# A change to a kernel

A Trainium2 kernel in raw Bass. Each change is traced through the code before it is run; then its result is given, and at the end why.

## The inputs

From the reference program:

~~~python
kernel_name = 'mk_conv_attn_hybrid_d4_conv_nchw512_r4_17d616'
~~~

The reference program's inputs, by name, type and shape:

~~~text
x: float32 [8, 128, 16, 16]
L0_conv_Wb: float32 [16, 128]
L0_conv_Wc: float32 [16, 128]
L0_conv_Wd: float32 [128, 128]
L0_conv_gamma: float32 [1]
L1_conv_W_qkv: float32 [384, 128]
L1_conv_b_qkv: float32 [384]
L1_conv_W_proj: float32 [128, 128]
L1_conv_b_proj: float32 [128]
L2_ffn_Wg: float32 [128, 8]
L2_ffn_W1: float32 [8, 128, 512]
L2_ffn_b1: float32 [8, 512]
L2_ffn_W2: float32 [8, 512, 128]
L2_ffn_b2: float32 [8, 128]
L3_attn_rope_cos: float32 [512, 16]
L3_attn_rope_sin: float32 [512, 16]
L3_attn_W_q: float32 [128, 128]
L3_attn_W_k: float32 [128, 128]
L3_attn_W_v: float32 [128, 128]
L3_attn_W_o: float32 [128, 128]
L3_attn_q_norm_w: float32 [16]
L3_attn_k_norm_w: float32 [16]
L3_ffn_router: float32 [128, 8]
L3_ffn_shared_gate: float32 [128, 64]
L3_ffn_shared_up: float32 [128, 64]
L3_ffn_shared_down: float32 [64, 128]
L3_ffn_W_gate: float32 [8, 128, 64]
L3_ffn_W_up: float32 [8, 128, 64]
L3_ffn_W_down: float32 [8, 64, 128]
~~~

## The kernel

This version passes the check below. Parts that the changes do not touch are left out, as marked.

~~~python
from contextlib import ExitStack
import concourse.bass as bass
from concourse import mybir
from concourse.alu_op_type import AluOpType as ALU
F32 = mybir.dt.float32
BF16 = mybir.dt.bfloat16
I32 = mybir.dt.int32
U32 = mybir.dt.uint32
ACT = mybir.ActivationFunctionType
AX = mybir.AxisListType
P = 128
IMAGES = 8
N = 256
TOKENS = IMAGES * N
GROUPS = 4
W = TOKENS // GROUPS
TILES = W // P
PAIR = W // N
NT = N // P
HEADS, HD = 8, 16
SLOTS = 4
TURNED = 2 * SLOTS
ROWS = HD + 1
EXPERTS = 8
FF = 512
FT = EXPERTS * FF // P
EH = 64
# ... lines 28 to 51 stand in the diff
    with ExitStack() as ctx:
        def sb(name, shape, dt=F32):
# ... lines 54 to 64 stand in the diff
        XN_T = sb("XN_T", [P, TOKENS])
        R_C = sb("R_C", [P, TOKENS])
        ident = sb("ident", [P, P])
        ones = sb("ones", [P, P])
        identb = sb("identb", [P, P], BF16)
# ... lines 70 to 90 left out
        Wo3 = sb("Wo3", [P, P])
# ... lines 92 to 95 left out
        router = sb("router", [P, EXPERTS])
        Wgate = sb("Wgate", [P, EXPERTS, EH])
        Wup = sb("Wup", [P, EXPERTS, EH])
        Wdown = sb("Wdown", [P, 4, P])
        Sgate = sb("Sgate", [P, EH])
        Sup = sb("Sup", [P, EH])
        Sdown = sb("Sdown", [EH, P])
        rows_f = sb("rows_f", [3 * EXPERTS, EXPERTS, EH])
        iota_i = sb("iota_i", [P, EXPERTS], I32)
        iota8 = sb("iota8", [P, EXPERTS])
        expert_rows = sb("expert_rows", [3 * EXPERTS, EXPERTS * EH], BF16)
# ... lines 107 to 113 left out
        shift = sb("shift", [P, TILES])
# ... lines 115 to 119 left out
        mv = sb("mv", [P, TILES, 2])
# ... lines 121 to 125 left out
        var = sb("var", [P, 2 * TILES * 2 * HEADS])
        rstd = sb("rstd", [P, 2 * TILES * 2 * HEADS])
        ntmp = sb("ntmp", [P, 2 * TILES * 2 * HEADS])
        top2 = sb("top2", [P, TOKENS // P, 8])
# ... lines 130 to 140 stand in the diff
                for k in range(RSQRT):
                    newton_step(on, link, k, y, v, t)
                return
            newton_step(on, link, 0, y, v, t)
            for _ in range(3):
                link(on.tensor_tensor(t, y, y, ALU.mult))
                link(on.tensor_tensor(t, t, v, ALU.mult))
                link(on.tensor_scalar(t, t, -0.5, 1.5, ALU.mult, ALU.add))
                link(on.tensor_tensor(y, t, y, ALU.mult))
# ... lines 150 to 167 left out
        s_wcT, s_wck, s_wp, s_wT, s_wk, s_b2 = (local(n) for n in (
            "conv_weights_turned", "conv_weights_kept", "bias_rows_placed", "weights_turned", "weights_kept", "b2_steps"))
# ... lines 170 to 172 left out
        s_ri, s_rg, s_r, s_rT, s_rTk = (local("l0_" + n) for n in ("rinv", "rinv_gamma", "r", "rT", "rT_kept"))
        s_st, s_mv, s_sq, s_gm, s_gmk = (local("l0_" + n) for n in ("stats", "moments", "squares", "group_moments", "group_moments_kept"))
        s_rs, s_xn, s_link, s_w3 = local("l0_rstd"), local("l0_xn"), local("l0_pool_steps"), local("rope_steps")
        p_m, a_m, d_m = local("l1_projected"), local("l1_q_stored"), local("l1_kv_stored")
        PARTS = 3
# ... lines 178 to 188 left out
        PREP = tuple((k, kind, half) for k in range(GROUPS) for kind, half in ((0, 0), (1, 0), (0, 1), (1, 1), (2, 0)))
        PREP_BANK = (B_L1,) * 8 + (0, 6, 2, 3) * 3
        PREP_TURN = tuple(L_PREP + 2 * (m // MADE) + (m % MADE) // 3 for m in range(len(PREP)))
        FIRST_PREPS = 11
# ... lines 193 to 581 left out
        UNITS = IMAGES * HEADS
        BURSTS = UNITS // 2
        HALVES = IMAGES * 2
        RING_S, RING_T = 3, 2
        AT_T, AT_MT, AT_PV = 3, 2, 5
        WARM = 4
        AT_OT, AT_ON, AT_Y, AT_XN, AT_XT = 8, 9, 11, 15, 17
        class LateGroups:
            PARTS = tuple(range(FIRST_PREPS, len(PREP)))
            AT = (0, 0, 1, 1, 3, 5, 6, 7, 8)
            BANK = (3, 4, 5, 3) + (5,) * 5
            DRIVE = {2: 2, 3: 1}
            LAST_GROUP = GROUPS - 1
            def __init__(self):
                self.s_made, self.s_kept, self.s_kept_v = sem("l1_late_made"), sem("l1_late_kept"), sem("l1_late_v_kept")
                self.s_steps, self.s_rs, self.s_xn = sem("l1_late_steps"), sem("l1_late_rstd"), sem("l1_late_xn")
# ... lines 598 to 603 left out
            def pe(self, pe, s):
                if s == AT_T:
                    for b in (RING_S, RING_S + 1):
                        self.wait_kept(pe, [i for i in range(len(self.PARTS)) if self.BANK[i] == b and self.AT[i] < AT_T][-1])
# ... lines 608 to 641 left out
            def dve(self, dve, s):
                for i, m in enumerate(self.PARTS):
                    k, kind, half = PREP[m]
                    if self.AT[i] == s and kind == 2:
                        dve.wait_ge(self.s_made, i + 1)
                        nc.vector.tensor_tensor(vall[:, k * TILES:(k + 1) * TILES, :, 0:HD],
                                                bank[self.BANK[i]][:, :].rearrange("p (t h d) -> p t h d", t=TILES, d=HD),
                                                bv_all[:, None, :].rearrange("p o (h d) -> p o h d", d=HD).broadcast_to([P, TILES, HEADS, HD]),
                                                ALU.add).then_inc(self.s_kept_v, 1)
            def pool(self, pool):
# ... lines 652 to 658 stand in the diff
            s_y, s_r, s_mv, s_rs, s_xn, s_xT, s_done = (sem(name + n) for n in ("_y", "_r", "_moments", "_rstd", "_xn", "_xnT", "_done"))
            s_link, s_link_p, s_zero6 = sem(name + "_steps"), sem(name + "_pool_steps"), sem(name + "_rows_zero")
            s_warm = sem(name + "_array_driven")
            width = 2 * (KEYS if windowed else N)
            def image_at(s, lag):
                n = (s - lag) // 4
                return n if (s - lag) % 4 == 0 and 0 <= n < IMAGES else None
# ... lines 666 to 672 stand in the diff
                def _(pe):
                    def operands(u):
                        image, half, j = u // HEADS, u % HEADS // SLOTS, u % SLOTS
                        at = slice(image * N, (image + 1) * N)
                        return half, 32 * j, at
                    def scores(u, t):
                        half, row, at = operands(u)
# ... lines 680 to 735 left out
                    def values(g):
# ... lines 737 to 742 left out
                        for kt in range(NT):
                            for j in range(SLOTS):
# ... lines 745 to 747 left out
                                if not windowed:
                                    ins = nc.tensor.matmul(to, v, E[:, kt * N:(kt + 1) * N], start=(kt == 0), stop=(kt == NT - 1),
                                                           skip_group_check=True)
                                elif kt == 0:
                                    ins = nc.tensor.matmul(to[:, 0:KEYS], v, E[:, 0:KEYS], start=True, stop=False, skip_group_check=True)
                                else:
                                    ins = nc.tensor.matmul(to[:, P:N], v, E[:, KEYS + WIN:2 * KEYS], start=False, stop=True,
                                                           skip_group_check=True)
                        ins.then_inc(s_PV, 1)
# ... lines 757 to 763 stand in the diff
                            for t in range(NT):
                                ins = nc.tensor.transpose(bank[7][:, t * P:(t + 1) * P],
                                                          XN_T[:, n * N + t * P:n * N + (t + 1) * P], ident[:, :])
                            ins.then_inc(s_xT, 1)
# ... lines 768 to 805 left out
                        if (n := image_at(s, AT_Y)) is not None:
                            pe.wait_ge(s_oTs, n + 1)
                            pe.wait_ge(s_sh, min(2 * n + 5, HALVES))
                            for t in range(NT):
# ... lines 810 to 815 stand in the diff
                        if late is not None and s >= 1:
                            late.act(act, s - 1)
                        if (n := image_at(s, AT_OT)) is not None:
                            act.wait_ge(s_PV, 2 * n + 2)
# ... lines 820 to 829 stand in the diff
                                ins = nc.scalar.activation(XN_T[:, a:a + P], R[:, a:a + P], ACT.Identity,
                                                           bias=shift[:, c:c + 1], scale=rstd[:, c:c + 1])
                            ins.then_inc(s_xn, 1)
                        for u in (2 * (s - AT_T), 2 * (s - AT_T) + 1):
                            if 0 <= u < UNITS:
                                act.wait_ge(s_T, u + 1)
                                if u >= TURNED:
                                    act.wait_ge(s_PV, (u - TURNED) // SLOTS + 1)
                                nc.scalar.activation(ET_all[:, u % TURNED, 0:width], bank[RING_S + u % RING_T][:, 0:width],
                                                     ACT.Exp).then_inc(s_E, 1)
                        if (n := image_at(s, AT_ON)) is not None:
                            act.wait_ge(s_oT, n + 1)
# ... lines 842 to 850 stand in the diff
                        if g >= 2:
                            dve.wait_ge(s_MT, g - 1)
                        nc.vector.tensor_reduce(shiftpad[:, g % 2, :, u % SLOTS, HD],
                                                bank[u % RING_S][:, 0:width].rearrange("p (t k) -> p t k", t=NT),
                                                AX.X, ALU.max, negate=True).then_inc(s_nm, 1)
                    for s in range(LAST):
# ... lines 857 to 879 left out
                        if (n := image_at(s, AT_Y)) is not None:
# ... lines 881 to 883 left out
                            nc.vector.tensor_tensor(R[:, at], bank[7][:, 0:N], R[:, at], ALU.add).then_inc(s_r, 1)
                            dve.wait_ge(s_r, n + 1)
                            if n >= PAIR:
                                dve.wait_ge(s_rs, n - 1)
                            for t in range(NT):
                                ins = nc.vector.bn_stats(stats[:, c + t, :], R[:, n * N + t * P:n * N + (t + 1) * P])
                            link(ins)
# ... lines 891 to 902 stand in the diff
                            pool.wait_ge(s_xn, n - 1)
                        link(nc.gpsimd.tensor_scalar(var[:, a:a + NT], mv[:, a:a + NT, 1], 1e-5, None, ALU.add))
                        rsqrt(nc.gpsimd, link, a, NT, fused=False)
                        link(nc.gpsimd.tensor_tensor(shift[:, a:a + NT], mv[:, a:a + NT, 0], rstd[:, a:a + NT], ALU.mult))
                        nc.gpsimd.tensor_scalar(shift[:, a:a + NT], shift[:, a:a + NT], -1.0, None, ALU.mult).then_inc(s_rs, 1)
        attention("l1", False, Wp1, Qp1, Kp1, LateGroups())
        layer1.close()
        QK3 = ctx.enter_context(nc.sbuf_tensor("QK3", [P, 4, TOKENS], F32))
        layer2 = ctx.enter_context(ExitStack())
        def sb2(name, shape, dt=F32):
            return layer2.enter_context(nc.sbuf_tensor(name, shape, dt))
# ... lines 914 to 917 left out
        ALL = TOKENS // P
        s_S, s_nm, s_E, s_ET, s_ETs, s_O = (sem("l2_" + n) for n in ("scores", "negmax", "exp", "ET", "ET_stored", "O"))
        s_r, s_st, s_mv, s_rs, s_xn, s_xT, s_done = (sem("l2_" + n) for n in (
            "r", "stats", "moments", "rstd", "xn", "xnT", "done"))
        s_lg, s_gap, s_e, s_p, s_pb, s_pbs = (sem("l2_" + n) for n in (
# ... lines 923 to 928 stand in the diff
            def _(pe):
# ... lines 930 to 935 stand in the diff
                            a = s * N + t * P
                            ins = nc.tensor.matmul(bank[s % 2][:, t * N:(t + 1) * N], XN_C[:, a:a + P], XN_C[:, s * N:(s + 1) * N],
                                                   start=True, stop=True)
                        ins.then_inc(s_S, 1)
                    if 0 <= (n := s - L_XT) < IMAGES:
                        pe.wait_ge(s_xn, n + 1)
# ... lines 942 to 957 left out
                    if 0 <= (n := s - L_ET) < IMAGES:
# ... lines 959 to 961 left out
                        for t in range(NT):
                            for kt in range(NT):
# ... lines 964 to 969 stand in the diff
                            ins = nc.tensor.matmul(bank[7][:, t * EXPERTS:(t + 1) * EXPERTS], XN_C[:, t * P:(t + 1) * P], Wg[:, :],
                                                   start=True, stop=True)
                        ins.then_inc(s_lg, 1)
# ... lines 973 to 981 left out
            def _(act):
                for s in range(TURNS):
                    if 0 <= (n := s - L_XN) < IMAGES:
                        act.wait_ge(s_rs, n // PAIR + 1)
                        if n >= PAIR:
                            act.wait_ge(s_xT, n - 1)
                        for t in range(n % PAIR * NT, (n % PAIR + 1) * NT):
                            a = n // PAIR * W + t * P
                            ins = nc.scalar.activation(xn_s[:, t * P:(t + 1) * P], R[:, a:a + P], ACT.Identity,
                                                       bias=shift[:, t:t + 1], scale=rstd[:, t:t + 1])
                        ins.then_inc(s_xn, 1)
                    if s < IMAGES:
                        act.wait_ge(s_nm, s + 1)
                        if s >= 2:
                            act.wait_ge(s_ET, s - 1)
                            act.wait_ge(s_ri, s - 1)
                        for t in range(NT):
# ... lines 999 to 1004 stand in the diff
                act.wait_ge(s_gap, 1)
                nc.scalar.activation(gate[:, 1, :], gate[:, 0, :], ACT.Exp).then_inc(s_e, 1)
                for k in range(4):
                    act.wait_ge(s_pb, k + 1)
                    nc.scalar.copy(PB[:, k // 2, k % 2 * W:(k % 2 + 1) * W], bank[k][:, :]).then_inc(s_pbs, 1)
            @block.vector
            def _(dve):
                link = Chain(dve, s_link)
                for s in range(TURNS):
                    if s < IMAGES:
# ... lines 1015 to 1017 left out
                        nc.vector.tensor_reduce(negmax[:, s % 2, 0, :], bank[s % 2][:, :].rearrange("p (t k) -> p t k", t=NT),
                                                AX.X, ALU.max, negate=True).then_inc(s_nm, 1)
                    if 0 <= (n := s - L_R) < IMAGES:
# ... lines 1021 to 1023 left out
                        for t in range(NT):
                            at = slice(n * N + t * P, n * N + (t + 1) * P)
# ... lines 1026 to 1031 stand in the diff
                        nc.vector.tensor_copy(ET_s[:, n % 2, :, :].rearrange("p k n -> p (k n)"), bank[2 + n % 2][:, :]).then_inc(s_ETs, 1)
                    if 0 <= (n := s - L_R) < IMAGES:
                        dve.wait_ge(s_r, n + 1)
                        if n % PAIR == 0 and n >= PAIR:
                            dve.wait_ge(s_rs, n // PAIR)
                        for t in range(NT):
                            ins = nc.vector.bn_stats(stats[:, c + t, :], R[:, n * N + t * P:n * N + (t + 1) * P])
                        ins.then_inc(s_st, 1)
                        dve.wait_ge(s_st, n + 1)
# ... lines 1041 to 1046 stand in the diff
                link(ins)
                nc.vector.tensor_tensor(gate[:, 0, :], top2[:, :, 1], top2[:, :, 0], ALU.subtract).then_inc(s_gap, 1)
                dve.wait_ge(s_e, 1)
                link(nc.vector.tensor_scalar(gate[:, 2, :], gate[:, 1, :], 1.0, None, ALU.add))
                link(nc.vector.reciprocal(gate[:, 3, :], gate[:, 2, :]))
                nc.vector.tensor_tensor(gate[:, 4, :], gate[:, 1, :], gate[:, 3, :], ALU.mult).then_inc(s_p, 1)
# ... lines 1053 to 1059 stand in the diff
                    link(nc.gpsimd.tensor_scalar(var[:, 0:TILES], mv[:, 0:TILES, 1], 1e-5, None, ALU.add))
                    rsqrt(nc.gpsimd, link, 0, TILES, fused=False)
                    link(nc.gpsimd.tensor_tensor(shift[:, 0:TILES], mv[:, 0:TILES, 0], rstd[:, 0:TILES], ALU.mult))
                    nc.gpsimd.tensor_scalar(shift[:, 0:TILES], shift[:, 0:TILES], -1.0, None, ALU.mult).then_inc(s_rs, 1)
# ... lines 1064 to 1067 left out
        s_sq, s_var, s_rot, s_cos, s_sum3, s_qp = (sem("l3_" + n) for n in (
            "squares", "mean_squares", "sines", "cosines", "rotated", "qk_ready"))
        s_qT, s_Ts, s_pad3 = sem("l3_qkT"), sem("l3_qkT_stored"), sem("l3_pads_set")
        s_link, s_link_p, s_mv2, s_rs2 = sem("ff_steps"), sem("ff_pool_steps"), sem("ff_moments"), sem("ff_rstd")
# ... lines 1072 to 1099 left out
        with nc.Block() as block:
# ... lines 1101 to 1281 left out
            def _(pool):
# ... lines 1283 to 1305 left out
                for s in range(LAST_FF):
# ... lines 1307 to 1315 left out
                    for part in range(2):
                        if (at := tile_at(s, SINES + part, 2)) is not None:
# ... lines 1318 to 1323 left out
                            if part == 0:
                                nc.gpsimd.tensor_tensor(y[:, :, :, 0:H], x[:, :, :, H:HD], sn[:, :, :, 0:H], ALU.mult)
# ... lines 1326 to 1467 stand in the diff
        "L3_attn_q_norm_w", "L3_attn_k_norm_w", "L3_ffn_router", "L3_ffn_shared_gate", "L3_ffn_shared_up",
        "L3_ffn_shared_down", "L3_ffn_W_gate", "L3_ffn_W_up", "L3_ffn_W_down"]
# ... lines 1470 to 1484 left out
~~~

## The check

Each version is built for the chip and then run in the instruction-level simulator with its race detector on. The run must end, and the outputs must be finite and agree with the reference within bounds. A version can fail by a data race, a semaphore race, a deadlock, NaN or inf, wrong values, a read of memory that it has not written, or a refusal by the build. The simulator fills memory that was never written with NaN and refuses most reads of bytes that still belong to an earlier tile.

## Change 1, to the kernel above

~~~diff
--- before.py
+++ after.py
@@ -28,24 +28,15 @@
 WIN = 32
 KEYS = WIN + P
 NO_KEY = -1.0e30
-class Signal:
-    def __init__(self, sem, per, ahead):
-        self.sem, self.per, self.ahead = sem, per, per if ahead else 0
-    def after(self, turn, count=None):
-        return turn * self.per + self.ahead + (self.per if count is None else count)
-    def before(self, turn):
-        return turn * self.per + self.ahead
 class Chain:
-    def __init__(self, eng, sem, idle=None):
-        self.eng, self.sem, self.idle, self.count, self.base = eng, sem, idle, 0, 0
+    def __init__(self, eng, sem):
+        self.eng, self.sem, self.count, self.base = eng, sem, 0, 0
     def turn(self, i, steps):
         self.base, self.count = i * steps, 0
     def __call__(self, ins):
         ins.then_inc(self.sem, 1)
         self.count += 1
         self.eng.wait_ge(self.sem, self.base + self.count)
-        if self.idle is not None:
-            self.eng.sem_inc(self.idle, 1)
     def ended(self, steps):
         assert self.count == steps, f"a turn has {self.count} linked steps, not {steps}"
 def kernel_body(nc, A, out):
@@ -54,11 +45,6 @@
             return ctx.enter_context(nc.sbuf_tensor(name, shape, dt))
         def sem(name):
             return ctx.enter_context(nc.semaphore(name))
-        def signal(name, per, ahead=False):
-            return Signal(nc.alloc_semaphore(name=name), per, ahead)
-        def over(signals):
-            nc.clear_and_free_semaphores([s.sem for s in signals])
-            nc.all_engine_barrier()
         bank = [ctx.enter_context(nc.psum_tensor(f"bank{k}", [P, 512], F32)) for k in range(8)]
         R = sb("R", [P, TOKENS])
         XN_C = sb("XN_C", [P, TOKENS])
@@ -130,11 +116,8 @@
         gate = sb("gate", [P, 5, TOKENS // P])
         y_s = sb("y_s", [P, W])
         xT_s = y_s
-        idle = sem("idle")
         X = A["x"].rearrange("b c h w -> c b (h w)")
         OUT = out.rearrange("b c h w -> c b (h w)")
-        def hold(eng):
-            eng.sem_inc(idle, 1)
         def rsqrt(on, link, a, n, fused=True):
             y, v, t = rstd[:, a:a + n], var[:, a:a + n], ntmp[:, a:a + n]
             if fused:
@@ -652,7 +635,34 @@
                 k = self.LAST_GROUP
                 group_root(Chain(pool, self.s_steps), k)
                 nc.gpsimd.tensor_scalar(shift0[:, k, :], shift0[:, k, :], -1.0, None, ALU.mult).then_inc(self.s_rs, 1)
-        def attention(name, windowed, Wp, Qp, Kp, late=None):
+        class LastImage:
+            def __init__(self, name):
+                self.s_steps, self.s_rs, self.s_xn, self.s_xT, self.s_done = (sem(name + n) for n in (
+                    "_steps", "_rstd", "_xn", "_xnT", "_done"))
+                self.n, self.c = IMAGES - 1, (IMAGES - 1) % PAIR * NT
+            def dve(self, dve):
+                link, c = Chain(dve, self.s_steps), self.c
+                link(nc.vector.tensor_scalar(var[:, c:c + NT], mv[:, c:c + NT, 1], 1e-5, None, ALU.add))
+                rsqrt(nc.vector, link, c, NT)
+                nc.vector.scalar_tensor_tensor(shift[:, c:c + NT], mv[:, c:c + NT, 0], -1.0, rstd[:, c:c + NT],
+                                               ALU.mult, ALU.mult).then_inc(self.s_rs, 1)
+            def act_scale(self, act):
+                act.wait_ge(self.s_rs, 1)
+                for t in range(NT):
+                    a, c = self.n * N + t * P, self.c + t
+                    ins = nc.scalar.activation(XN_T[:, a:a + P], R[:, a:a + P], ACT.Identity,
+                                               bias=shift[:, c:c + 1], scale=rstd[:, c:c + 1])
+                ins.then_inc(self.s_xn, 1)
+            def pe(self, pe, to):
+                pe.wait_ge(self.s_xn, 1)
+                for t in range(NT):
+                    a = self.n * N + t * P
+                    ins = nc.tensor.transpose(to[:, t * P:(t + 1) * P], XN_T[:, a:a + P], ident[:, :])
+                ins.then_inc(self.s_xT, 1)
+            def act_keep(self, act, to):
+                act.wait_ge(self.s_xT, 1)
+                nc.scalar.copy(XN_C[:, self.n * N:(self.n + 1) * N], to[:, 0:N]).then_inc(self.s_done, 1)
+        def attention(name, windowed, Wp, Qp, Kp, late=None, weights=None):
             s_S, s_nm, s_T, s_E = (sem(name + n) for n in ("_scores", "_negmax", "_scoresT", "_exp"))
             s_MT, s_sh, s_PV = (sem(name + n) for n in ("_shift_turned", "_shift_added", "_PV"))
             s_o, s_OT, s_on, s_oT, s_oTs = (sem(name + n) for n in ("_o", "_oTurned", "_o_scaled", "_oBack", "_oBack_stored"))
@@ -666,7 +676,7 @@
             def half_at(s, lag):
                 g = (s - lag) // 2
                 return g if (s - lag) % 2 == 0 and 0 <= g < HALVES else None
-            LAST = 4 * (IMAGES - 1) + AT_XT + 1
+            LAST = 4 * (IMAGES - 2) + AT_XT + 1
             drive = {s: 2 for s in range(WARM)} if late is None else late.DRIVE
             with nc.Block() as block:
                 @block.tensor
@@ -757,7 +767,7 @@
                     for s in range(LAST):
                         if late is not None:
                             late.pe(pe, s)
-                        if (n := image_at(s, AT_XT)) is not None:
+                        if (n := image_at(s, AT_XT)) is not None and n < IMAGES - 1:
                             pe.wait_ge(s_xn, n + 1)
                             pe.wait_ge(s_sh, min(2 * n + 8, HALVES))
                             pe.wait_ge(s_r, min(n + 2, IMAGES))
@@ -810,6 +820,14 @@
                                 ins = nc.tensor.matmul(bank[7][:, t * P:(t + 1) * P], oT[:, t * P:(t + 1) * P], Wp[:, :],
                                                        start=True, stop=True)
                             ins.then_inc(s_y, 1)
+                        if weights is not None:
+                            if (n := image_at(s, AT_XT + 2)) is not None and n * NT < len(weights.tiles):
+                                pe.wait_ge(s_done, n + 1)
+                                weights.logits(pe, n * NT, range(n * NT, (n + 1) * NT), bank[RING_S + RING_T])
+                            if s in (LAST - 2, LAST - 1):
+                                if s == LAST - 2:
+                                    pe.wait_ge(weights.s_sh, 1)
+                                weights.turn(pe, s - LAST + 2, bank[RING_S + RING_T])
                 @block.scalar
                 def _(act):
                     for s in range(LAST):
@@ -820,10 +838,10 @@
                             if n >= 1:
                                 act.wait_ge(s_OT, n)
                             nc.scalar.copy(o_raw[:, :, :].rearrange("p f n -> p (f n)"), bank[6][:, :]).then_inc(s_o, 1)
-                        if (n := image_at(s, AT_XT)) is not None:
+                        if (n := image_at(s, AT_XT)) is not None and n < IMAGES - 1:
                             act.wait_ge(s_xT, n + 1)
                             nc.scalar.copy(XN_C[:, n * N:(n + 1) * N], bank[7][:, 0:N]).then_inc(s_done, 1)
-                        if (n := image_at(s, AT_XN)) is not None:
+                        if (n := image_at(s, AT_XN)) is not None and n < IMAGES - 1:
                             act.wait_ge(s_rs, n + 1)
                             for t in range(NT):
                                 a, c = n * N + t * P, n % PAIR * NT + t
@@ -842,9 +860,16 @@
                             if n >= 1:
                                 act.wait_ge(s_y, n)
                             nc.scalar.copy(oT[:, :], bank[7][:, 0:N]).then_inc(s_oTs, 1)
+                        if weights is not None:
+                            if s == BURSTS + 1:
+                                weights.exp(act)
+                            if s in (LAST - 2, LAST - 1):
+                                weights.keep(act, s - LAST + 2, bank[RING_S + RING_T])
                 @block.vector
                 def _(dve):
                     link = Chain(dve, s_link)
+                    if weights is not None:
+                        weight_link = Chain(dve, weights.s_steps)
                     def highest(u):
                         g = u // SLOTS
                         dve.wait_ge(s_S, u + 1)
@@ -891,12 +916,15 @@
                             for t in range(NT):
                                 ins = nc.vector.bn_aggr(mv[:, c + t, :], stats[:, c + t, :])
                             ins.then_inc(s_mv, 1)
+                        if weights is not None:
+                            for k in WEIGHT_STEPS.get(s - BURSTS, ()):
+                                weights.dve(dve, weight_link, k, bank[RING_S + RING_T])
                 @block.gpsimd
                 def _(pool):
                     if late is not None:
                         late.pool(pool)
                     link = Chain(pool, s_link_p)
-                    for n in range(IMAGES):
+                    for n in range(IMAGES - 1):
                         a = n % PAIR * NT
                         pool.wait_ge(s_mv, n + 1)
                         if n >= PAIR:
@@ -923,6 +951,7 @@
             "logits", "gap", "gap_exp", "gates", "gate_rows", "gate_rows_kept"))
         s_link, s_link_p, s_ri = sem("l2_steps"), sem("l2_pool_steps"), sem("l2_rinv")
         L_ET, L_O, L_R, L_XN, L_XT, L_LG = 1, 2, 2, 5, 6, 7
+        last1 = LastImage("l1_last")
         TURNS = IMAGES + L_LG
         with nc.Block() as block:
             @block.tensor
@@ -930,6 +959,8 @@
                 pe.wait_ge(w_l2, 14 * 16)
                 for s in range(TURNS):
                     if s < IMAGES:
+                        if s == IMAGES - 1:
+                            pe.wait_ge(last1.s_done, 1)
                         if s >= 2:
                             pe.wait_ge(s_E, s - 1)
                         for t in range(NT):
@@ -964,6 +995,8 @@
                                 ins = nc.tensor.transpose(bank[2 + n % 2][:, kt * N + t * P:kt * N + (t + 1) * P],
                                                           E_s[:, n % 2, t, kt * P:(kt + 1) * P], ident[:, :])
                         ins.then_inc(s_ET, 1)
+                    if s == 3:
+                        last1.pe(pe, bank[6])
                     if 0 <= (n := s - L_LG) < IMAGES:
                         pe.wait_ge(s_done, n + 1)
                         for t in range(n * NT, (n + 1) * NT):
@@ -999,6 +1032,10 @@
                             ins = nc.scalar.activation(E_s[:, s % 2, t, :], bank[s % 2][:, t * N:(t + 1) * N], ACT.Exp,
                                                        bias=negmax[:, s % 2, 0, t:t + 1], accum_out=rowsum[:, s % 2, 0, t:t + 1])
                         ins.then_inc(s_E, 1)
+                    if s == 2:
+                        last1.act_scale(act)
+                    if s == 3:
+                        last1.act_keep(act, bank[6])
                     if 0 <= (n := s - L_XT) < IMAGES:
                         act.wait_ge(s_xT, n + 1)
                         nc.scalar.copy(XN_C[:, n * N:(n + 1) * N], bank[6][:, 0:N]).then_inc(s_done, 1)
@@ -1026,6 +1063,8 @@
                             ins = nc.vector.scalar_tensor_tensor(R[:, at], bank[4 + n % 2][:, t * P:(t + 1) * P],
                                                                  rinv[:, n % 2, 0, t:t + 1], R[:, at], ALU.mult, ALU.add)
                         ins.then_inc(s_r, 1)
+                    if s == 1:
+                        last1.dve(dve)
                     if 0 <= (n := s - L_ET) < IMAGES:
                         dve.wait_ge(s_ET, n + 1)
                         nc.vector.reciprocal(rinv[:, n % 2, 0, 0:NT], rowsum[:, n % 2, 0, :]).then_inc(s_ri, 1)
@@ -1041,6 +1080,13 @@
                         for t in range(NT):
                             ins = nc.vector.bn_aggr(mv[:, c + t, :], stats[:, c + t, :])
                         ins.then_inc(s_mv, 1)
+                        if n == IMAGES - 1:
+                            dve.wait_ge(s_mv, n + 1)
+                            dve.wait_ge(s_xn, n - 1)
+                            link(nc.vector.tensor_scalar(var[:, 0:TILES], mv[:, 0:TILES, 1], 1e-5, None, ALU.add))
+                            rsqrt(nc.vector, link, 0, TILES)
+                            nc.vector.scalar_tensor_tensor(shift[:, 0:TILES], mv[:, 0:TILES, 0], -1.0, rstd[:, 0:TILES],
+                                                           ALU.mult, ALU.mult).then_inc(s_rs, 1)
                 dve.wait_ge(s_lg, IMAGES)
                 for t in range(ALL):
                     ins = nc.vector.max(top2[:, t, :], bank[7][:, t * EXPERTS:(t + 1) * EXPERTS])
@@ -1053,7 +1099,8 @@
             @block.gpsimd
             def _(pool):
                 link = Chain(pool, s_link_p)
-                for k in range(IMAGES // PAIR):
+                pool.wait_ge(last1.s_xn, 1)
+                for k in range(IMAGES // PAIR - 1):
                     pool.wait_ge(s_mv, (k + 1) * PAIR)
                     if k >= 1:
                         pool.wait_ge(s_xn, k * PAIR)
@@ -1326,142 +1373,213 @@
                             else:
                                 nc.gpsimd.tensor_tensor(y[:, :, :, H:HD], x[:, :, :, 0:H], sn[:, :, :, H:HD], ALU.mult).then_inc(s_rot, 1)
         layer2.close()
-        attention("l3", True, Wo3, QK3[:, 0:2, :], QK3[:, 2:4, :])
         pr = sb("pr", [P, 4, ALL, EXPERTS])
         best = sb("best", [P, 3, ALL])
         top2i = sb("top2i", [P, ALL, 8], U32)
         top2f = sb("top2f", [P, ALL, 8])
         w_parts = sb("w_parts", [P, ALL, PARTS, EXPERTS], BF16)
         wT = sb("wT", [PARTS * EXPERTS, TOKENS], BF16)
-        s_lg, s_sh, s_pe, s_wp, s_wT, s_rT, s_rc = (sem("l3_" + n) for n in (
-            "logits", "shifted", "router_exp", "weight_parts", "weightsT", "residualT", "residual_c"))
-        s_link = sem("router_steps")
+        class ExpertWeights:
+            def __init__(self, name, tiles):
+                self.s_lg, self.s_sh, self.s_pe, self.s_wp, self.s_wT, self.s_kept, self.s_steps = (sem(name + n) for n in (
+                    "_logits", "_shifted", "_exp", "_parts", "_turned", "_kept", "_steps"))
+                self.tiles, self.last = tiles, tiles[-1]
+            def logits(self, pe, first, tiles, to):
+                for i, t in enumerate(tiles):
+                    ins = nc.tensor.matmul(to[:, (first + i) * EXPERTS:(first + i + 1) * EXPERTS], XN_C[:, t * P:(t + 1) * P],
+                                           router[:, :], start=True, stop=True)
+                if tiles[-1] == self.last:
+                    ins.then_inc(self.s_lg, 1)
+            def exp(self, act):
+                at = slice(self.tiles[0], self.last + 1)
+                act.wait_ge(self.s_sh, 1)
+                nc.scalar.activation(pr[:, 1, at, :], pr[:, 0, at, :], ACT.Exp).then_inc(self.s_pe, 1)
+            def dve(self, dve, link, k, to):
+                count = len(self.tiles)
+                wide = [P, count, EXPERTS]
+                at = slice(self.tiles[0], self.last + 1)
+                p0, p1, p2, p3 = (pr[:, n, at, :] for n in range(4))
+                parts = [w_parts[:, at, part, :] for part in range(PARTS)]
+                scores = to[:, 0:count * EXPERTS].rearrange("p (t e) -> p t e", e=EXPERTS)
+                if k == 0:
+                    dve.wait_ge(self.s_lg, 1)
+                    link(nc.vector.tensor_reduce(best[:, 0, at], scores, AX.X, ALU.max))
+                elif k == 1:
+                    nc.vector.tensor_tensor(p0, scores, best[:, 0, at, None].broadcast_to(wide), ALU.subtract).then_inc(self.s_sh, 1)
+                elif k == 2:
+                    dve.wait_ge(self.s_pe, 1)
+                    link(nc.vector.tensor_reduce(best[:, 1, at], p1, AX.X, ALU.add))
+                elif k == 3:
+                    link(nc.vector.reciprocal(best[:, 2, at], best[:, 1, at]))
+                elif k == 4:
+                    link(nc.vector.tensor_tensor(p2, p1, best[:, 2, at, None].broadcast_to(wide), ALU.mult))
+                elif k == 5:
+                    for t in self.tiles:
+                        ins = nc.vector.max(top2[:, t, :], pr[:, 2, t, :])
+                    link(ins)
+                elif k == 6:
+                    for t in self.tiles:
+                        ins = nc.vector.max_index(top2i[:, t, :], top2[:, t, :], pr[:, 2, t, :])
+                    link(ins)
+                elif k == 7:
+                    link(nc.vector.tensor_copy(top2f[:, at, :], top2i[:, at, :]))
+                elif k in (8, 9):
+                    link(nc.vector.tensor_tensor((p0, p3)[k - 8], iota8[:, None, :].broadcast_to(wide),
+                                                 top2f[:, at, k - 8:k - 7].broadcast_to(wide), ALU.is_equal))
+                elif k == 10:
+                    link(nc.vector.tensor_tensor(p0, p0, p3, ALU.add))
+                elif k == 11:
+                    link(nc.vector.tensor_tensor(p3, p0, p2, ALU.mult))
+                elif k in (12, 14):
+                    link(nc.vector.tensor_copy(parts[(k - 12) // 2], p3))
+                elif k in (13, 15):
+                    link(nc.vector.tensor_tensor(p3, p3, parts[(k - 13) // 2], ALU.subtract))
+                else:
+                    nc.vector.tensor_copy(parts[PARTS - 1], p3).then_inc(self.s_wp, 1)
+            def turn(self, pe, i, to):
+                if i == 0:
+                    pe.wait_ge(self.s_wp, 1)
+                else:
+                    pe.wait_ge(self.s_kept, i)
+                for j in range(TILES):
+                    ins = nc.tensor.matmul(to[0:PARTS * EXPERTS, j * P:(j + 1) * P], w_parts[:, self.tiles[0] + i * TILES + j, :, :],
+                                           identb[:, :], start=True, stop=True)
+                ins.then_inc(self.s_wT, 1)
+            def keep(self, act, i, to):
+                a = (self.tiles[0] + i * TILES) * P
+                act.wait_ge(self.s_wT, i + 1)
+                nc.scalar.copy(wT[:, a:a + W], to[0:PARTS * EXPERTS, :]).then_inc(self.s_kept, 1)
+        WEIGHT_STEPS = {0: (0, 1), 2: (2, 3, 4), 3: (5,), 4: (6, 7), 5: (8, 9, 10, 11), 6: (12, 13, 14, 15, 16)}
+        late_weights = ExpertWeights("l3_w_late", range(ALL // 2, ALL))
+        attention("l3", True, Wo3, QK3[:, 0:2, :], QK3[:, 2:4, :], None, ExpertWeights("l3_w_early", range(ALL // 2)))
+        BLOCKS = 5
+        STEPS = GROUPS * BLOCKS
+        D_LAG4, C_RING = 2, 4
+        B_OTHER = 7
+        s_G, s_Up, s_si, s_m, s_rw, s_c, s_Dn = (sem("ex_" + n) for n in (
+            "gate", "up", "silu", "product", "weights", "weighted", "down"))
+        s_sum, s_out = sem("ex_sum"), [sem(f"out_stored{b}") for b in range(2)]
+        LATE_STEPS = {3: (0, 1), 4: (2, 3, 4), 5: (5, 6, 7), 6: (8, 9, 10, 11), 7: (12, 13, 14, 15, 16)}
+        last3 = LastImage("l3_last")
+        a_s = sb("a_s", [P, C_RING, W])
+        c_s = sb("c_s", [P, C_RING, W])
+        out_s = sb("out_s", [P, 2, W])
+        def ex_rows(q):
+            return P if q % BLOCKS < 4 else EH
+        def weighted_up_to(q):
+            return q // BLOCKS * 4 + min(q % BLOCKS, 4)
         with nc.Block() as block:
             @block.tensor
             def _(pe):
-                for t in range(ALL):
-                    ins = nc.tensor.matmul(bank[4][:, t * EXPERTS:(t + 1) * EXPERTS], XN_C[:, t * P:(t + 1) * P],
-                                           router[:, :], start=True, stop=True)
-                ins.then_inc(s_lg, 1)
-                for t in range(ALL):
-                    nc.tensor.transpose(bank[t // TILES][:, t % TILES * P:(t % TILES + 1) * P], R[:, t * P:(t + 1) * P],
-                                        ident[:, :]).then_inc(s_rT, 1)
-                pe.wait_ge(s_rc, GROUPS)
-                pe.wait_ge(s_wp, 1)
-                for t in range(ALL):
-                    nc.tensor.matmul(bank[t // TILES][0:PARTS * EXPERTS, t % TILES * P:(t % TILES + 1) * P],
-                                     w_parts[:, t, :, :], identb[:, :], start=True, stop=True).then_inc(s_wT, 1)
+                for q in range(STEPS + D_LAG4):
+                    if q < STEPS:
+                        g, b = divmod(q, BLOCKS)
+                        m = ex_rows(q)
+                        if q >= 2:
+                            pe.wait_ge(s_si, q - 1)
+                        nc.tensor.matmul(bank[q % 2][0:m, :], Wgate[:, 2 * b:2 * b + 2, :] if b < 4 else Sgate[:, :],
+                                         XN_C[:, g * W:(g + 1) * W], start=True, stop=True).then_inc(s_G, 1)
+                        if q >= 2:
+                            pe.wait_ge(s_m, q - 1)
+                        nc.tensor.matmul(bank[2 + q % 2][0:m, :], Wup[:, 2 * b:2 * b + 2, :] if b < 4 else Sup[:, :],
+                                         XN_C[:, g * W:(g + 1) * W], start=True, stop=True).then_inc(s_Up, 1)
+                        if b < 4:
+                            r = g * 4 + b
+                            if r >= 2:
+                                pe.wait_ge(s_c, r - 1)
+                            if g >= 2:
+                                pe.wait_ge(late_weights.s_kept, g - 1)
+                            nc.tensor.matmul(bank[4 + r % 2][:, :], expert_rows[:, b * P:(b + 1) * P],
+                                             wT[:, g * W:(g + 1) * W], start=True, stop=True).then_inc(s_rw, 1)
+                    if (d := q - D_LAG4) >= 0:
+                        g, b = divmod(d, BLOCKS)
+                        to = bank[6 + g % 2]
+                        if b == 0:
+                            if g == 1:
+                                pe.wait_ge(late_weights.s_sh, 1)
+                            if g == 2:
+                                pe.wait_ge(late_weights.s_kept, 2)
+                            if g >= 2:
+                                pe.wait_ge(s_sum, g - 1)
+                            for t in range(TILES):
+                                a = g * W + t * P
+                                nc.tensor.matmul(to[:, t * P:(t + 1) * P], R[:, a:a + P], ident[:, :],
+                                                 start=(t == 0), stop=False, skip_group_check=True)
+                        m = ex_rows(d)
+                        if b < 4:
+                            pe.wait_ge(s_c, weighted_up_to(d) + 1)
+                        else:
+                            pe.wait_ge(s_m, d + 1)
+                        nc.tensor.matmul(to[:, :], Wdown[:, b, :] if b < 4 else Sdown[:, :], c_s[0:m, d % C_RING, :],
+                                         start=False, stop=(b == BLOCKS - 1), skip_group_check=True).then_inc(s_Dn, 1)
+                    if q == 1:
+                        last3.pe(pe, bank[B_OTHER])
+                    if q == 2:
+                        pe.wait_ge(last3.s_done, 1)
+                        late_weights.logits(pe, 0, late_weights.tiles, bank[B_OTHER])
+                    if q in (8, 9):
+                        pe.wait_ge(s_sum, 1)
+                        late_weights.turn(pe, q - 8, bank[6])
             @block.scalar
             def _(act):
-                act.wait_ge(s_sh, 1)
-                nc.scalar.activation(pr[:, 1, :, :], pr[:, 0, :, :], ACT.Exp).then_inc(s_pe, 1)
-                for g in range(GROUPS):
-                    act.wait_ge(s_rT, (g + 1) * TILES)
-                    nc.scalar.copy(R_C[:, g * W:(g + 1) * W], bank[g][:, :]).then_inc(s_rc, 1)
-                for g in range(GROUPS):
-                    act.wait_ge(s_wT, (g + 1) * TILES)
-                    nc.scalar.copy(wT[:, g * W:(g + 1) * W], bank[g][0:PARTS * EXPERTS, :])
+                for q in range(STEPS):
+                    m = ex_rows(q)
+                    act.wait_ge(s_G, q + 1)
+                    if q >= C_RING:
+                        act.wait_ge(s_m, q - C_RING + 1)
+                    nc.scalar.activation(a_s[0:m, q % C_RING, :], bank[q % 2][0:m, :], ACT.Silu).then_inc(s_si, 1)
+                    if q == 0:
+                        last3.act_scale(act)
+                    if q == 1:
+                        last3.act_keep(act, bank[B_OTHER])
+                    if q == 3:
+                        late_weights.exp(act)
+                    if q in (8, 9):
+                        late_weights.keep(act, q - 8, bank[6])
+                act.wait_ge(s_Dn, STEPS)
+                g = GROUPS - 1
+                act.wait_ge(s_out[g % 2], 16)
+                nc.scalar.copy(out_s[0:64, g % 2, :], bank[6 + g % 2][0:64, :]).then_inc(s_sum, 1)
             @block.vector
             def _(dve):
-                link = Chain(dve, s_link)
-                wide = [P, ALL, EXPERTS]
-                dve.wait_ge(s_lg, 1)
-                logits = bank[4][:, 0:ALL * EXPERTS].rearrange("p (t e) -> p t e", e=EXPERTS)
-                link(nc.vector.tensor_reduce(best[:, 0, :], logits, AX.X, ALU.max))
-                nc.vector.tensor_tensor(pr[:, 0, :, :], logits, best[:, 0, :, None].broadcast_to(wide), ALU.subtract).then_inc(s_sh, 1)
-                dve.wait_ge(s_pe, 1)
-                link(nc.vector.tensor_reduce(best[:, 1, :], pr[:, 1, :, :], AX.X, ALU.add))
-                link(nc.vector.reciprocal(best[:, 2, :], best[:, 1, :]))
-                link(nc.vector.tensor_tensor(pr[:, 2, :, :], pr[:, 1, :, :], best[:, 2, :, None].broadcast_to(wide), ALU.mult))
-                for t in range(ALL):
-                    ins = nc.vector.max(top2[:, t, :], pr[:, 2, t, :])
-                link(ins)
-                for t in range(ALL):
-                    ins = nc.vector.max_index(top2i[:, t, :], top2[:, t, :], pr[:, 2, t, :])
-                link(ins)
-                link(nc.vector.tensor_copy(top2f[:, :, :], top2i[:, :, :]))
-                for n in range(2):
-                    link(nc.vector.tensor_tensor(pr[:, 3 * n, :, :], iota8[:, None, :].broadcast_to(wide),
-                                                 top2f[:, :, n:n + 1].broadcast_to(wide), ALU.is_equal))
-                link(nc.vector.tensor_tensor(pr[:, 0, :, :], pr[:, 0, :, :], pr[:, 3, :, :], ALU.add))
-                link(nc.vector.tensor_tensor(pr[:, 3, :, :], pr[:, 0, :, :], pr[:, 2, :, :], ALU.mult))
-                for part in range(PARTS - 1):
-                    link(nc.vector.tensor_copy(w_parts[:, :, part, :], pr[:, 3, :, :]))
-                    link(nc.vector.tensor_tensor(pr[:, 3, :, :], pr[:, 3, :, :], w_parts[:, :, part, :], ALU.subtract))
-                nc.vector.tensor_copy(w_parts[:, :, PARTS - 1, :], pr[:, 3, :, :]).then_inc(s_wp, 1)
-        a_s = sb("a_s", [P, 2, W])
-        c_s = sb("c_s", [P, 2, W])
-        BLOCKS = 5
-        s_G, s_Up, s_si = (signal(n, BLOCKS) for n in ("ex_gate", "ex_up", "ex_silu"))
-        s_m, s_c, s_Dn = (signal(n, BLOCKS, True) for n in ("ex_product", "ex_weighted", "ex_down"))
-        def two_before(n):
-            return n - 1 if n >= 2 else -n
-        s_rw = signal("ex_weights", BLOCKS - 1)
-        s_out, s_sum = signal("out_stored", 16, True), signal("ex_sum", 1, True)
-        with nc.Block() as block:
-            @block.tensor
-            def _(pe):
-                pe.sem_inc(s_Dn.sem, s_Dn.ahead)
-                with pe.Fori(0, GROUPS) as i:
-                    for s in range(BLOCKS + 1):
-                        if s < BLOCKS:
-                            m = P if s < 4 else EH
-                            pe.wait_ge(s_m.sem, s_m.after(i, two_before(s)))
-                            if s == 4:
-                                hold(pe)
-                            for to, w, done in ((bank[s % 2], Wgate[:, 2 * s:2 * s + 2, :] if s < 4 else Sgate[:, :], s_G),
-                                                (bank[2 + s % 2], Wup[:, 2 * s:2 * s + 2, :] if s < 4 else Sup[:, :], s_Up)):
-                                nc.tensor.matmul(to[0:m, :], w, XN_C[:, bass.ds(i * W, W)], start=True, stop=True).then_inc(done.sem, 1)
-                            if s < 4:
-                                pe.wait_ge(s_c.sem, s_c.after(i, s - 1 if s >= 2 else s - 2))
-                                hold(pe)
-                                nc.tensor.matmul(bank[4 + s % 2][:, :], expert_rows[:, s * P:(s + 1) * P],
-                                                 wT[:, bass.ds(i * W, W)], start=True, stop=True).then_inc(s_rw.sem, 1)
-                        n = s - 1
-                        if n >= 0:
-                            if n == 0:
-                                pe.wait_ge(s_sum.sem, s_sum.before(i))
-                            pe.wait_ge(s_c.sem, s_c.after(i, n + 1))
-                            m = P if n < 4 else EH
-                            nc.tensor.matmul(bank[6][:, :], Wdown[:, n, :] if n < 4 else Sdown[:, :], c_s[0:m, n % 2, :],
-                                             start=(n == 0), stop=(n == BLOCKS - 1)).then_inc(s_Dn.sem, 1)
-            @block.scalar
-            def _(act):
-                with act.Fori(0, GROUPS) as i:
-                    for n in range(BLOCKS):
-                        m = P if n < 4 else EH
-                        act.wait_ge(s_G.sem, s_G.after(i, n + 1))
-                        act.wait_ge(s_m.sem, s_m.after(i, two_before(n)))
-                        nc.scalar.activation(a_s[0:m, n % 2, :], bank[n % 2][0:m, :], ACT.Silu).then_inc(s_si.sem, 1)
-            @block.vector
-            def _(dve):
-                for ahead in (s_sum, s_m, s_c):
-                    dve.sem_inc(ahead.sem, ahead.ahead)
-                with dve.Fori(0, GROUPS) as i:
-                    for n in range(BLOCKS):
-                        m = P if n < 4 else EH
-                        dve.wait_ge(s_Up.sem, s_Up.after(i, n + 1))
-                        dve.wait_ge(s_si.sem, s_si.after(i, n + 1))
-                        dve.wait_ge(s_Dn.sem, s_Dn.after(i, two_before(n)))
-                        nc.vector.tensor_tensor(c_s[0:m, n % 2, :], a_s[0:m, n % 2, :], bank[2 + n % 2][0:m, :],
-                                                ALU.mult).then_inc(s_m.sem, 1)
-                        dve.wait_ge(s_m.sem, s_m.after(i, n + 1))
-                        if n < 4:
-                            dve.wait_ge(s_rw.sem, s_rw.after(i, n + 1))
-                            nc.vector.tensor_tensor(c_s[:, n % 2, :], c_s[:, n % 2, :], bank[4 + n % 2][:, :],
-                                                    ALU.mult).then_inc(s_c.sem, 1)
-                        else:
-                            dve.sem_inc(s_c.sem, 1)
-                    dve.wait_ge(s_Dn.sem, s_Dn.after(i))
-                    dve.wait_ge(s_out.sem, s_out.before(i))
-                    nc.vector.tensor_tensor(y_s[:, :], bank[6][:, :], R_C[:, bass.ds(i * W, W)], ALU.add).then_inc(s_sum.sem, 1)
+                last3.dve(dve)
+                link = Chain(dve, late_weights.s_steps)
+                def weigh(q):
+                    r = weighted_up_to(q)
+                    dve.wait_ge(s_m, q + 1)
+                    dve.wait_ge(s_rw, r + 1)
+                    nc.vector.tensor_tensor(c_s[:, q % C_RING, :], c_s[:, q % C_RING, :], bank[4 + r % 2][:, :],
+                                            ALU.mult).then_inc(s_c, 1)
+                for q in range(STEPS + 1):
+                    if q < STEPS:
+                        m = ex_rows(q)
+                        dve.wait_ge(s_Up, q + 1)
+                        dve.wait_ge(s_si, q + 1)
+                        if q >= C_RING:
+                            dve.wait_ge(s_Dn, q - C_RING + 1)
+                        nc.vector.tensor_tensor(c_s[0:m, q % C_RING, :], a_s[0:m, q % C_RING, :], bank[2 + q % 2][0:m, :],
+                                                ALU.mult).then_inc(s_m, 1)
+                        if q % BLOCKS < 4:
+                            weigh(q)
+                    g = (q - D_LAG4 - 1) // BLOCKS
+                    if (q - D_LAG4 - 1) % BLOCKS == BLOCKS - 1 and 0 <= g < GROUPS - 1:
+                        dve.wait_ge(s_Dn, (g + 1) * BLOCKS)
+                        if g >= 2:
+                            dve.wait_ge(s_out[g % 2], 16)
+                        nc.vector.tensor_copy(out_s[:, g % 2, :], bank[6 + g % 2][:, :]).then_inc(s_sum, 1)
+                    for k in LATE_STEPS.get(q, ()):
+                        late_weights.dve(dve, link, k, bank[B_OTHER])
+                dve.wait_ge(s_Dn, STEPS)
+                g = GROUPS - 1
+                dve.wait_ge(s_out[g % 2], 16)
+                nc.vector.tensor_copy(out_s[64:P, g % 2, :], bank[6 + g % 2][64:P, :]).then_inc(s_sum, 1)
             @block.sync
             def _(sp):
-                sp.sem_inc(s_out.sem, s_out.ahead)
-                with sp.Fori(0, GROUPS) as i:
-                    sp.wait_ge(s_sum.sem, s_sum.after(i))
-                    sp.dma_start(OUT[:, bass.ds(i * PAIR, PAIR), :], y_s[:, :].rearrange("p (b n) -> p b n", n=N)).then_inc(s_out.sem, 16)
-                sp.wait_ge(s_out.sem, 16 * (GROUPS + 1))
+                for g in range(GROUPS):
+                    sp.wait_ge(s_sum, g + 1 if g < GROUPS - 1 else GROUPS + 1)
+                    sp.dma_start(OUT[:, g * PAIR:(g + 1) * PAIR, :], out_s[:, g % 2, :].rearrange("p (b n) -> p b n", n=N)).then_inc(s_out[g % 2], 16)
+                for b in range(2):
+                    sp.wait_ge(s_out[b], 32)
 _INS = ["x", "L0_conv_Wb", "L0_conv_Wc", "L0_conv_Wd", "L0_conv_gamma", "L1_conv_W_qkv", "L1_conv_b_qkv",
         "L1_conv_W_proj", "L1_conv_b_proj", "L2_ffn_Wg", "L2_ffn_W1", "L2_ffn_b1", "L2_ffn_W2", "L2_ffn_b2",
         "L3_attn_rope_cos", "L3_attn_rope_sin", "L3_attn_W_q", "L3_attn_W_k", "L3_attn_W_v", "L3_attn_W_o",
~~~

### Trace

1. The diff, in order.
 - Signal, `signal`, `over`, `hold`, `idle` and the `idle` argument of `Chain` go.
 - `LastImage` is new, with five semaphores per instance. It touches var, rstd, shift and mv [2:4], XN_T and XN_C of image 7, and a bank passed in.
 - `attention`: LAST falls to 4*6+17+1 = 42, XN/XT skip image 7, the pool loop runs 7 images, and weight hooks use bank 5.
 - Layer 2: last1 on bank 6 at s = 1, 2, 3. The fourth group's root moves from Pool to DVE.
 - `ExpertWeights` comes in early and late instances.
 - The expert block is unrolled: 20 steps, banks 0-7, a_s and c_s rings of 4, out_s of 2, and the residual added on the PE.

2. Does LAST = 42 cut off anything for image 7? BURSTS is 32, so the ET copies end at s = 34. AT_Y for n = 7 is s = 28+11 = 39, and AT_XT for n = 6 is s = 41. XN for n = 7 would be 43 and is excluded. DVE at n = 7 waits s_rs >= 6 and Pool gives 7. PE at s = 41 waits s_r >= 8, met at s = 39. All are reachable.

3. last1 data. DVE at l1 n = 7 leaves moments in mv[:, 2:4] (c = 7%2*2). In layer 2, image 0 writes mv[0:2] at s = 2 and image 1 writes mv[2:4] at s = 3. `last1.dve` runs at s = 1, ahead of both, and DVE's own `dve.wait_ge(s_r, n + 1)`, which waits for a later DVE instruction and comes before each of these writes, orders the read first. Pool begins with `pool.wait_ge(last1.s_xn, 1)`, so rstd and shift [2:4] are not rewritten under ACT.

4. last1 waits. ACT s = 2 waits s_rs from DVE s = 1. PE s = 3 waits s_xn from ACT s = 2. ACT s = 3 waits s_xT. PE reaches its s = 3 call after ET n = 2, which needs ACT's s = 2 exp and DVE's ET copy of image 0 at s = 1. No cycle. Among printed lines bank 6 is next written by XT n = 0 at s = 6, after s_xn >= 1. That increment comes from ACT s = 5, after `act_keep` on ACT's strict FIFO. XN_C image 7 is first read by scores at s = 7, behind `pe.wait_ge(last1.s_done, 1)`. R image 7 is changed by DVE at s = 9, downstream of those scores, so ACT's earlier read is ordered.

5. Fourth group on DVE, n = 7 at s = 9: it waits s_mv 8 and s_xn 6. s_xn 6 is ACT's image 5 at s = 10, which needs s_rs 3 from Pool k = 2 (s_mv 6) and s_xT 4 from PE s = 9. Can PE s = 9 depend on DVE beyond this point? XT n = 3 needs s_xn 4 from ACT s = 8, so the printed waits do not. s_rs receives three Pool increments, then DVE's, which is ordered because s_xn 6 implies s_rs 3. ACT's wait for 4 at n = 6 has one source, and the old reads of shift by images 4 and 5 are finished.

6. Early weights in l3. Logits go to bank 5 at s = 19, 23, 27, 31 after s_done n+1. `tiles[-1] == self.last` holds only at n = 3, giving one s_lg. Each matmul has start=True on its own 8 columns; it clears bits but not data, as the Trainium skill's PSUM page states, so earlier logits survive. DVE steps run at s = 32, 34, 35, 36, 37, 38; the exp runs on ACT at 33. PE s = 40 waits s_sh and s_wp before overwriting bank 5, and s = 41 waits s_kept 1. Does another user hold bank 5 after s = 19? S uses 0-2, T 3-4, PV 6, output 7; the turned-shift and oTurned banks are in lines left out. LateGroups puts bank 5 to work through s = 8 in the same routine, which suggests it is spare, but does not prove it.

7. pr, top2 and w_parts: early covers tiles 0-7, late 8-15, disjoint. Step 8 overwrites p0 after step 2 waited s_pe, so the exp has read it. wT columns are (0 + i*4)*128 and (8 + i*4)*128: groups 0, 1 and 2, 3.

8. Expert banks 0-5. G at q waits s_si q-1, so bank q%2's silu of q-2 is done. Up waits s_m q-1 likewise. rw waits s_c r-1. For q = 7, r = 4+2 = 6 on both PE and DVE, bank 4. Rings: DVE at q waits s_Dn q-3, freeing c_s slot q-4; ACT waits s_m q-3. `weigh` waits its own s_m q+1 before working in place. At b = 4 `a_s`, `c_s`, `Sdown` and the gate and up outputs use 64 rows.

9. Bank 7. q = 1: last3 transpose. q = 2: PE waits last3.s_done, then writes logits. DVE reads at q = 3, giving s_sh. Group 1's residual starts at d = 5, q = 7, behind late s_sh. XN_C image 7 is used by G at q = 15, later than s_done. DVE q = 3 waits s_lg from PE q = 2, whose Down waits s_c 1 from DVE q = 0. No cycle.

10. Bank 6. Group 0 ends at d = 4, q = 6; DVE q = 7 copies it, s_sum 1, then makes s_wp the same trip. PE q = 8 waits s_sum 1 and s_wp, and turns; ACT q = 8 keeps; q = 9 repeats after s_kept 1. Group 2 starts at q = 12 behind s_kept 2. rw for g = 2 at q = 10 waits s_kept 1 and g = 3 waits 2. Group 3 in bank 7 at q = 17 waits s_sum 2, from DVE q = 12.

11. Residual: `start=(t == 0)` clears the bank's bits; t = 1..3 find clear bits and overwrite; five Downs then accumulate. R is token-major, so R.T @ ident gives channel by token, as the old R_C did.

12. s_sum could be met by the wrong increment: can ACT's last one arrive before DVE's third, satisfying sp's wait for 3? ACT waits s_Dn 20, which needs s_m 20 from DVE q = 19, after the q = 17 copy. Ordered. The total is 3+2 = 5 = GROUPS+1. ACT and DVE read bank 7 together but on rows 0-63 and 64-127; the skill's PSUM page allows different quadrants. s_out[1] is 16 until group 3's store, which needs s_sum 5. Final waits are 32 each, two stores apiece.

13. Space and semaphores: a_s and c_s grow 4096 bytes each and out_s adds 4096, 12 KiB in all, after layer2 closed. Semaphores rise by about 16. Neither total can be formed from the printed lines. Remaining uses of `signal` or `idle` would also be in lines left out.

14. Weighing: no printed line shows a fault. The riskiest new access is the reuse of bank 6 between group 0 and group 2 for the turned weights, closed by `pe.wait_ge(s_sum, 1)` and `pe.wait_ge(late_weights.s_kept, 2)`. The residual risk is bank 5 in attention and the space total. The forecast is a pass.

Verdict before the run: it passes the check (chance of passing: 82 in 100).

### Result

The version passed the check. It also gave the right result on a Trainium2 chip.

## Why change 1 passed

A near version failed with a semaphore race:

~~~text
SemaphoreRace: DVE (I-8298) waits for semaphore $236 out_stored >= 16, which can be met by SP (I-8316) (incremented it to 16) and also by SP (I-8318) (incremented it to 32): on hardware the wait may pass after either.
~~~

From that version to this one (the hunks that bear on the fault; 4 others are left out):

~~~diff
--- before.py
+++ after.py
@@ -1464,5 +1459,5 @@
         s_G, s_Up, s_si, s_m, s_rw, s_c, s_Dn = (sem("ex_" + n) for n in (
             "gate", "up", "silu", "product", "weights", "weighted", "down"))
-        s_sum, s_out = sem("ex_sum"), sem("out_stored")
+        s_sum, s_out = sem("ex_sum"), [sem(f"out_stored{b}") for b in range(2)]
         LATE_STEPS = {3: (0, 1), 4: (2, 3, 4), 5: (5, 6, 7), 6: (8, 9, 10, 11), 7: (12, 13, 14, 15, 16)}
         last3 = LastImage("l3_last")
@@ -1544,5 +1539,5 @@
                 act.wait_ge(s_Dn, STEPS)
                 g = GROUPS - 1
-                act.wait_ge(s_out, 16 * (GROUPS - 2))
+                act.wait_ge(s_out[g % 2], 16)
                 nc.scalar.copy(out_s[0:64, g % 2, :], bank[6 + g % 2][0:64, :]).then_inc(s_sum, 1)
             @block.vector
@@ -1571,11 +1566,11 @@
                         dve.wait_ge(s_Dn, (g + 1) * BLOCKS)
                         if g >= 2:
-                            dve.wait_ge(s_out, 16 * (g - 1))
+                            dve.wait_ge(s_out[g % 2], 16)
                         nc.vector.tensor_copy(out_s[:, g % 2, :], bank[6 + g % 2][:, :]).then_inc(s_sum, 1)
                     for k in LATE_STEPS.get(q, ()):
                         late_weights.dve(dve, link, k, bank[B_OTHER])
                 dve.wait_ge(s_Dn, STEPS)
-                dve.wait_ge(s_out, 16 * (GROUPS - 2))
                 g = GROUPS - 1
+                dve.wait_ge(s_out[g % 2], 16)
                 nc.vector.tensor_copy(out_s[64:P, g % 2, :], bank[6 + g % 2][64:P, :]).then_inc(s_sum, 1)
             @block.sync
@@ -1583,6 +1578,7 @@
                 for g in range(GROUPS):
                     sp.wait_ge(s_sum, g + 1 if g < GROUPS - 1 else GROUPS + 1)
-                    sp.dma_start(OUT[:, g * PAIR:(g + 1) * PAIR, :], out_s[:, g % 2, :].rearrange("p (b n) -> p b n", n=N)).then_inc(s_out, 16)
-                sp.wait_ge(s_out, 16 * GROUPS)
+                    sp.dma_start(OUT[:, g * PAIR:(g + 1) * PAIR, :], out_s[:, g % 2, :].rearrange("p (b n) -> p b n", n=N)).then_inc(s_out[g % 2], 16)
+                for b in range(2):
+                    sp.wait_ge(s_out[b], 32)
 _INS = ["x", "L0_conv_Wb", "L0_conv_Wc", "L0_conv_Wd", "L0_conv_gamma", "L1_conv_W_qkv", "L1_conv_b_qkv",
         "L1_conv_W_proj", "L1_conv_b_proj", "L2_ffn_Wg", "L2_ffn_W1", "L2_ffn_b1", "L2_ffn_W2", "L2_ffn_b2",
~~~

The output store is where this could most easily have broken. `out_s` has two halves, and SP may have the stores of groups 0 and 1 in flight together: each needs only its `s_sum` value. DVE must know that store 0 has landed before group 2 refills half 0.

The near version counted all stores on one `s_out`, and DVE waited for `16 * (g - 1)` = 16 at g = 2. The message names that wait, met by either of two SP increments, to 16 or 32. They are likely the stores of groups 0 and 1. The Trainium skill's DMA page gives the same rule: with two in-flight DMAs on one semaphore, the later one's engine completions can fill the count, so each in-flight slot needs its own.

Here `s_out` is a list with `then_inc(s_out[g % 2], 16)`. At g = 2, `dve.wait_ge(s_out[g % 2], 16)` reads `s_out[0]`, raised so far only by store 0. Store 2 needs `s_sum` 3, which follows that wait. At g = 3, ACT and DVE wait for 16 on `s_out[1]`. Only store 1 can supply it, since store 3 needs `s_sum` = GROUPS+1 = 5, given after both waits. Each final wait for 32 needs both stores of its half.

The trace in hindsight. The forecast was right. Step 12 decided it for the last group: `s_out[1]` stays at 16 until group 3's store, which needs `s_sum` 5. It did not trace the g = 2 wait on `s_out[0]`, the wait named in the near version's message, nor say why one counter would fail.



Step 6 leaned on left-out lines and a guess about bank 5, and step 13 could not form its totals. The simulator pass settles both for the checker: the build found room, and no bank conflict was reported. The chip gave the right result too.

To carry over. When a store buffer gets a second slot, list every DMA that can be in flight at each wait on its completion semaphore. If two can raise that semaphore before the wait, and neither is ordered after the other's increment, a count of 16 does not identify which slot is free.
